# Two attention layers with experts, then linear attention with routed experts

A Trainium2 kernel in Tile, and a series of changes to it. Each change is traced through the code, then its result is given.

The kernel runs two softmax-attention layers beside a first expert layer, then linear attention beside a second expert layer, over 8192 tokens held as 16 groups of four 128-row tiles. In the second expert layer `send` scatters token rows into `xslot`, `routed` loads each tile's expert weights into `e_w` and scatters results into `back`, and `finish` combines `back` with the attention rows and stores `out`. Matmuls and transposes run on PE into PSUM banks of the tags `mm`, `tr` and `sc`, ScalarE and VectorE empty the banks, SP moves plain data and GpSimd issues the scatters. Data dependencies and slots are tracked automatically, with a few waits added by `after`. At the end `arrange` computes a list schedule from `needs` and fixes each engine's order by edges that carry no wait.

## The inputs

The reference program's inputs, by name, type and shape:

~~~text
L0_attn_x: float32 [32, 256, 128]
L0_attn_ln1_g: float32 [2, 128]
L0_attn_ln1_b: float32 [2, 128]
L0_attn_ln2_g: float32 [2, 128]
L0_attn_ln2_b: float32 [2, 128]
L0_attn_wq: float32 [2, 128, 128]
L0_attn_bq: float32 [2, 128]
L0_attn_wk: float32 [2, 128, 128]
L0_attn_bk: float32 [2, 128]
L0_attn_wv: float32 [2, 128, 128]
L0_attn_bv: float32 [2, 128]
L0_attn_wo: float32 [2, 128, 128]
L0_attn_w1: float32 [2, 128, 512]
L0_attn_b1: float32 [2, 512]
L0_attn_w2: float32 [2, 512, 128]
L0_ffn_router_w: float32 [64, 128]
L0_ffn_w_gate: float32 [64, 128, 96]
L0_ffn_w_up: float32 [64, 128, 96]
L0_ffn_w_down: float32 [64, 96, 128]
L0_ffn_ws_gate_up: float32 [128, 192]
L0_ffn_ws_down: float32 [96, 128]
L1_attn_Wq: float32 [128, 128]
L1_attn_bq: float32 [128]
L1_attn_Wk: float32 [2, 128, 128]
L1_attn_bk: float32 [2, 128]
L1_attn_Wv: float32 [2, 128, 128]
L1_attn_bv: float32 [2, 128]
L1_attn_Wo: float32 [128, 128]
L1_attn_bo: float32 [128]
L1_attn_ln_g: float32 [128]
L1_attn_ln_b: float32 [128]
L1_ffn_gate_w: float32 [128, 32]
L1_ffn_shared_gate_w: float32 [128, 256]
L1_ffn_shared_up_w: float32 [128, 256]
L1_ffn_shared_down_w: float32 [256, 128]
L1_ffn_routed_gate_w: float32 [32, 128, 256]
L1_ffn_routed_up_w: float32 [32, 128, 256]
L1_ffn_routed_down_w: float32 [32, 256, 128]
~~~

## The kernel

This version passes the check below. Parts that the changes do not touch are left out, as marked.

~~~python
import heapq
import math
from contextlib import ExitStack
import concourse.bass as bass
import concourse.tile as tile
from concourse import mybir
from concourse._compat import with_exitstack
F32 = mybir.dt.float32
I32 = mybir.dt.int32
U32 = mybir.dt.uint32
AF = mybir.ActivationFunctionType
ALU = mybir.AluOpType
AX = mybir.AxisListType
PSUM = bass.MemoryType.PSUM
DRAM = bass.MemoryType.DRAM
P = 128
BATCH, SEQ, D = 32, 256, 128
T = BATCH * SEQ
NT = T // P
GT = 4
NG = NT // GT
GW = GT * P
LAYERS, HEADS, DPH, FF0 = 2, 2, 64, 512
E0, K0, C0, F0 = 64, 8, 64, 96
E1, F1 = 32, 256
H1, D1, O1 = 16, 8, 2
S1 = 96
EPS = 1e-5
GELU = 1.702
GAP = {"PE": 0, "DVE": -80, "Activation": -110, "Pool": -25, "SP": 0}
FOLLOWS = {"_first": "_wf", "_first_work": "_wf", "_mid": "_wa", "_mid_work": "_wa", "_w1": "_w0", "_wk1": "_wk0"}
CONSTS = {"ident": P, "tri": P, "bmask": P, "bones": H1, "rotq": SEQ, "rotk": SEQ}
SMALL0 = {
    "attn": LAYERS * 4 * D, "w1": LAYERS * FF0, "w2": LAYERS * FF0, "g1": LAYERS, "b1": LAYERS,
    "g2": LAYERS, "b2": LAYERS, "bq": LAYERS, "bk": LAYERS, "bv": LAYERS, "fb": LAYERS * 4,
    "router": E0, "sgu": 2 * F0,
}
SMALL1 = {
    "wq": D, "wkv": 4 * D, "wo": D, "bq": 1, "lg": 1, "lb": 1, "router": E1,
    "sg": F1, "su": F1, "sd": F1,
}
def columns(sizes):
    at, out = 0, {}
    for name, n in sizes.items():
        out[name] = (at, at + n)
        at += n
    return out, at
@with_exitstack
def recurrent_kernel(ctx: ExitStack, tc: tile.TileContext, x, consts, small0, wsd, wgu, wd, small1, bias1, wr, out):
    nc = tc.nc
    vec, act, pool, pe, sp = nc.vector, nc.scalar, nc.gpsimd, nc.tensor, nc.sync
    def bcast(ap, axis, n):
        ap = ap.unsqueeze(axis)
        return ap.broadcast_to([n if i == axis else s for i, s in enumerate(ap.shape)])
    manual = []
    def after(ins, name, kind, reason):
        manual.append((ins.name, name))
        tc.add_manual_dep(ins, name, kind, reason=reason)
    keep = ctx.enter_context(tc.tile_pool(name="keep", bufs=1))
    dram = ctx.enter_context(tc.tile_pool(name="dram", bufs=1, space=DRAM))
    psum = ctx.enter_context(tc.tile_pool(name="psum", bufs=4, space=PSUM))
    def bank(tag="mm", bufs=2):
        return psum.tile([P, GW], F32, tag=tag, name=f"ps_{tag}", bufs=bufs)
    tab0 = dram.tile([T + P, D + E0], F32, name="tab0")
    sums0 = dram.tile([2 * (T + P), D], F32, name="sums0")
    moe0 = [sums0[i * (T + P) : (i + 1) * (T + P)] for i in range(2)]
    xslot = dram.tile([S1 * P, D + 1], F32, name="xslot")
    back = dram.tile([T + S1 * P, D], F32, name="back")
    moe1 = dram.tile([T, D], F32, name="moe1")
    def rows(ap, g):
        return ap[g * GW : (g + 1) * GW].rearrange("(t p) d -> p t d", p=P)
    s_rows = keep.tile([P, NT, D + 1], F32, name="s_rows")
# ... lines 73 to 75 left out
    con = keep.tile([P, n_cc], F32, name="con")
    def const(name):
        return con[:, cc[name][0] : cc[name][1]]
    ident = const("ident")
    half = keep.tile([P, 1], F32, name="half")
    vec.memset(half, 0.5)
    power = keep.tile([P, GT], F32, name="power")
    vec.memset(power, -0.5)
    def normed(wk, src, dst, on=pool):
        st = wk.tile([P, GT, 6], F32, name="bn_st")
        mv = wk.tile([P, GT, 2], F32, name="bn_mv", bufs=3)
        rs = wk.tile([P, 2, GT], F32, name="bn_rs", bufs=3)
# ... lines 88 to 106 left out
    def transposed(src):
        ps = bank("tr", 2)
        for j in range(GT):
            pe.transpose(ps[:, j * P : (j + 1) * P], src[:, j], ident)
        return ps
    order = mybir.DependencyInfo(mybir.DependencyClass.NoSync, mybir.DependencyReason.DATA)
    waits = mybir.DependencyInfo(mybir.DependencyClass.Sync, mybir.DependencyReason.DATA)
    INL = 6
    EARLY, TANH = 4, 8
# ... lines 116 to 118 left out
    def par1(name, at=0, n=None):
        a, b = s1[name]
        t, a, b = (at1["sw_c"], a - cut, b - cut) if a >= cut else (at1["sw_a"], a, b)
        return t[:, a + at : b if n is None else a + at + n]
    def room(pool_, gs):
        for g in gs:
            x_at[g] = pool_.tile([P, GT, D], F32, name=f"x_{g}")
            xt_at[g] = pool_.tile([P, GW], F32, name=f"xt_{g}")
            if g % 4 == 0:
                hots[g // 4] = pool_.tile([P, NT // 4, E1], F32, name=f"hot_{g // 4}")
    def hot_of(g):
        return hots[g // 4][:, g % 4 * GT : (g % 4 + 1) * GT]
    def begin1(pool_):
        t = at1["sw_c"] = pool_.tile([P, n_s1 - cut], F32, name="sw_c")
        sp.dma_start(t, small1[:, cut:])
        at1["rank"] = pool_.tile([P, NT], F32, name="rank")
        at1["before"] = pool_.tile([P, NG + 1, E1], F32, name="before")
        vec.memset(at1["before"][:, 0], 0.0)
        at1["ones"] = pool_.tile([P, P], F32, name="ones")
        vec.memset(at1["ones"], 1.0)
        at1["eiota"] = pool_.tile([P, E1], F32, name="eiota")
        pool.iota(at1["eiota"], [[-1, E1]], base=E1, channel_multiplier=0, allow_small_or_imprecise_dtypes=True)
        room(pool_, range(EARLY))
    works = []
    def work(n):
        return works[len(works) > 1 and n % 3 > 0]
    def route(g):
        wk = works[0] if g < EARLY else work(g)
        tl = slice(g * GT, (g + 1) * GT)
        gr = wk.tile([P, GT, D], F32, tag="gate", name="c_g")
        sp.dma_start(gr, rows(moe0[0], g))
        more = wk.tile([P, GT, D], F32, tag="chan", name="c_m")
# ... lines 151 to 162 left out
        xn = wk.tile([P, GT, D], F32, tag="tok", name="c_xn")
# ... lines 164 to 175 left out
        top = wk.tile([P, GT], F32, name="c_top", bufs=3)
# ... lines 177 to 180 left out
        which = wk.tile([P, GT], F32, name="c_fi")
        vec.tensor_reduce(which, hot, AX.X, ALU.max)
        vec.tensor_tensor(hot, bcast(at1["eiota"], 1, GT), bcast(which, 2, E1), ALU.is_equal)
        score = wk.tile([P, GT], F32, name="c_sc")
# ... lines 185 to 189 left out
        cum = wk.tile([P, GT, E1], F32, name="c_cum")
# ... lines 191 to 200 left out
        pos = wk.tile([P, GT, E1], F32, name="c_pos")
# ... lines 202 to 204 left out
    def shared1(g, home=None):
        wk = works[0] if g < EARLY else work(g)
        xt = xt_at[g]
        hs = wk.tile([P, 2, GW], F32, tag="wide", name="f_h", bufs=1)
# ... lines 209 to 230 left out
        ys = wk.tile([P, GT, D], F32, tag="out", name="f_y")
        act.activation(ys, ps.rearrange("p (t d) -> p t d", d=D), AF.Copy, scale=0.5 if home is None and g < TANH else 1.0)
        sp.dma_start(rows(moe1, g), ys)
        yield
    def run(*steps):
        steps = list(steps)
        while steps:
            for i in list(steps):
                if next(i, steps) is steps:
                    steps.remove(i)
                yield
    def drain(i):
        for _ in i:
            pass
    def rolling(steps, lag):
        live, n = [], 0
        while n < len(steps) or live:
            if n < len(steps):
                live.append(steps[n])
                n += 1
            for _ in range(lag):
                for i in list(live):
                    if next(i, live) is live:
                        live.remove(i)
                    yield
    def begin(g):
        yield from route(g)
        if g >= INL:
            yield from shared1(g)
    with ExitStack() as c0:
        w0 = c0.enter_context(tc.tile_pool(name="w0", bufs=1, side="right"))
        wk = c0.enter_context(tc.tile_pool(name="wk0", bufs=2, side="right"))
        ca, cf = ExitStack(), ExitStack()
        wa = ca.enter_context(tc.tile_pool(name="wa", bufs=2, side="right"))
        wf = cf.enter_context(tc.tile_pool(name="wf", bufs=2))
        zero = wf.tile([P, GT * (D + 1)], F32, name="zero", bufs=1)
        pool.memset(zero, 0.0)
        s0, n_s0 = columns(SMALL0)
        sw = w0.tile([P, n_s0], F32, name="sw0")
        sd = w0.tile([F0, D], F32, name="sd0")
        def fetch(g):
            xi = wf.tile([P, GT, D], F32, name="x_in", bufs=3)
            sp.dma_start(xi, rows(x, g))
            return xi
# ... lines 275 to 280 left out
        for i in range(2):
            sp.dma_start(moe0[i][T:], zero[:, :D])
        def par(name, at=0, n=None):
            a, b = s0[name]
            return sw[:, a + at : b if n is None else a + at + n]
        fold = w0.tile([P, LAYERS, 7], F32, name="fold")
        def fold_in():
            for l in range(LAYERS):
                ps = bank()
                for i in range(7):
                    w = par("attn", (4 * l + i) * D, D) if i < 3 else par("w1", l * FF0 + (i - 3) * P, P)
                    pe.matmul(ps[:, i : i + 1], w, par(("b1", "b2")[i >= 3], l, 1), start=True, stop=True)
                for i, name in enumerate(("bq", "bk", "bv")):
                    vec.tensor_tensor(fold[:, l, i : i + 1], ps[:, i : i + 1], par(name, l, 1), ALU.add)
                vec.tensor_tensor(fold[:, l, 3:], ps[:, 3:7], par("fb", 4 * l, 4), ALU.add)
                vec.tensor_scalar(fold[:, l, 3:], fold[:, l, 3:], GELU, None, ALU.mult)
                vec.tensor_scalar(par("attn", 4 * l * D, 3 * D), par("attn", 4 * l * D, 3 * D), par("g1", l, 1), None, ALU.mult)
                vec.tensor_scalar(par("w1", l * FF0, FF0), par("w1", l * FF0, FF0), par("g2", l, 1), None, ALU.mult)
            vec.tensor_scalar(par("w2"), par("w2"), 1.0 / GELU, None, ALU.mult)
            vec.tensor_scalar(sd, sd, 0.5, None, ALU.mult)
        iot = wf.tile([P, GW], F32, name="iot", bufs=1)
        for h in range(2):
            pool.iota(iot[h * E0 : (h + 1) * E0], [[-1, GW]], base=T - h * GW, channel_multiplier=0, allow_small_or_imprecise_dtypes=True)
        ciota = wf.tile([E0, C0], F32, name="ciota", bufs=1)
        pool.iota(ciota, [[1, C0]], base=0, channel_multiplier=0, allow_small_or_imprecise_dtypes=True)
        cand = wf.tile([P, NG // 4, C0], F32, name="cand", bufs=1)
        keys, lent, found = {}, {}, []
        def enter(g):
            xn = s_all[:, g * GT : (g + 1) * GT]
            xi = fetched.pop(g, None) or fetch(g)
            normed(wk, xi, xn)
            yield
            sp.dma_start(rows(tab0, g)[:, :, :D], xn)
            ps = transposed(xn)
            xt = wf.tile([P, GW], F32, name="xs", bufs=5)
            act.copy(xt, ps)
            lent[g] = xt
            yield
        def choose(p):
            sel = wf.tile([P, GT, 2, E0], F32, name="sel")
            for h in range(2):
# ... lines 322 to 327 left out
                nm = wf.tile([P, GT], F32, name="r_nm")
                vec.tensor_reduce(nm, lg3, AX.X, ALU.max, negate=True)
                ex = wf.tile([P, GT, E0], F32, name="r_ex")
                rep = wf.tile([P, GT, E0], F32, name="r_rep")
                m8 = wf.tile([P, GT, K0], F32, name="r_m8")
# ... lines 333 to 338 left out
                su = wf.tile([P, GT], F32, name="r_su")
# ... lines 340 to 343 left out
                wt = wf.tile([P, GT, E0], F32, name="r_wt")
# ... lines 345 to 351 left out
            if p % 2 == 0:
                keys[p // 2] = wf.tile([P, 2 * GW], F32, name="key", bufs=2)
# ... lines 354 to 357 left out
        def shared(g):
# ... lines 359 to 362 left out
            hs = wk.tile([F0, GW], F32, tag="h", name="s_h")
# ... lines 364 to 370 left out
            ys = wk.tile([P, GT, D], F32, tag="y", name="s_y")
# ... lines 372 to 374 left out
        def largest(dst, src):
            for r in range(C0 // 8):
                c8 = dst[:, r * 8 : (r + 1) * 8]
                vec.max(c8, src)
                found.append(vec.match_replace(out=src, in_to_replace=c8, in_values=src, imm_value=0.0))
                yield
        gidx = w0.tile([P, E0 // 2], I32, name="gidx")
        sidx = w0.tile([P, E0 // 2], I32, name="sidx")
        def places():
            top = wf.tile([P, C0], F32, name="top", bufs=1)
            yield from largest(top, cand.rearrange("p q c -> p (q c)"))
            both = wf.tile([E0, 2 * C0], F32, name="both", bufs=1)
# ... lines 387 to 390 left out
            first = wf.tile([E0, C0], F32, name="first", bufs=1)
            yield from largest(first, both)
            slot = wf.tile([E0, 2, C0], F32, name="slot", bufs=1)
# ... lines 394 to 405 left out
        def experts(q):
            wg = wk.tile([P, 4, 2 * F0], F32, name="e_wg")
            sp.dma_start(wg, wgu[:, 4 * q : 4 * q + 4])
            wdn = wk.tile([F0, 4, D], F32, name="e_wd")
            sp.dma_start(wdn, wd[:, 4 * q : 4 * q + 4])
            gx = wk.tile([P, 2, D + E0], F32, name="e_gx")
# ... lines 412 to 420 left out
            xg = wk.tile([P, 4 * C0], F32, name="e_xg")
# ... lines 422 to 430 left out
            hs = wk.tile([F0, 4 * C0], F32, tag="h", name="e_h")
# ... lines 432 to 443 left out
            ye = wk.tile([P, 2, D], F32, tag="y", name="e_y")
# ... lines 445 to 458 left out
        def norm_t(g, copy):
            xs = s_all[:, g * GT : (g + 1) * GT]
            z = wk.tile([P, GT, D], F32, name="z", bufs=4)
            normed(wk, xs, z)
            yield
            ps = transposed(z)
            xt = wk.tile([P, GW], F32, tag="xt", name="xt", bufs=4)
            copy(xt, ps)
            yield xt
        def project(g, l, got):
# ... lines 469 to 473 left out
            for i, rot in enumerate(("rotq", "rotk")):
                ps = bank()
                pe.matmul(ps, w[i], xt, start=True, stop=True)
                t = wa.tile([P, GW], F32, name=f"a_qk{i}", bufs=4)
# ... lines 478 to 486 left out
            v = wa.tile([P, GT, D], F32, name="a_v", bufs=4)
# ... lines 488 to 490 left out
        def softmax(gs, l, qkv, early):
            at = {}
            def scores(g, b):
# ... lines 494 to 503 left out
                nm = wa.tile([P, 4], F32, name="a_nm", bufs=4)
# ... lines 505 to 507 left out
            def exp(g, b, sc, nm):
                pr = wa.tile([P, 4, SEQ], F32, name="a_pr", bufs=3)
                su = wa.tile([P, 4], F32, name="a_su", bufs=4)
# ... lines 511 to 524 left out
            def turn(g, b, pr):
                pt = wa.tile([P, 2, HEADS, SEQ], F32, name="a_pt", bufs=2)
                for k in range(2):
                    pts = bank("tr", 2)
                    for n in range(4):
                        pe.transpose(pts[:, n * P : (n + 1) * P], pr[:, n, k * P : (k + 1) * P], ident)
                    act.copy(pt[:, k], pts.rearrange("p (h q) -> p h q", q=SEQ))
                return (pt,)
            def mix(g, b, pt):
# ... lines 534 to 541 left out
                if b == 0:
                    at[g] = wa.tile([P, GW], F32, name="a_at")
                act.activation(at[g][:, b * SEQ : (b + 1) * SEQ], av[:, :SEQ], AF.Identity, bias=fold[:, l, 2:3])
                return ()
            def add(g, b):
                if b == 0:
                    return None
                ps = bank()
                for j in range(GT):
                    pe.matmul(
                        ps[:, j * D : (j + 1) * D], at[g][:, j * P : (j + 1) * P], par("attn", (4 * l + 3) * D, D),
                        start=True, stop=True,
                    )
                xs = s_all[:, g * GT : (g + 1) * GT]
                vec.tensor_tensor(xs, ps.rearrange("p (t d) -> p t d", d=D), xs, ALU.add)
                return None
            stages = (scores, exp, turn, mix, add)
            items = [(g, b) for g in gs for b in range(2)]
            live = {}
            for t in range(len(items) + len(stages) - 1):
                for n in reversed(range(len(stages))):
                    if 0 <= t - n < len(items):
                        g, b = items[t - n]
                        live[g, b] = stages[n](g, b, *live.pop((g, b), ()))
                        yield
        def widen(xt, l, got, g):
            hs = []
            for f in range(4):
                ps = bank()
                pe.matmul(ps, par("w1", l * FF0 + f * P, P), xt, start=True, stop=True)
                h = wk.tile([P, GW], F32, name="m_h", bufs=12)
                act.activation(h, ps, AF.Silu, scale=GELU, bias=fold[:, l, 3 + f : 4 + f])
                hs.append(h)
                yield
            got[g] = hs
        def second_norm(g, got):
            for got[g] in norm_t(g, act.copy):
                yield
        def narrow(g, l, hs):
            ps = bank()
            for j in range(GT):
                for f in range(4):
                    pe.matmul(
                        ps[:, j * D : (j + 1) * D], hs[f][:, j * P : (j + 1) * P], par("w2", l * FF0 + f * D, D),
                        start=f == 0, stop=f == 3,
                    )
# ... lines 588 to 591 left out
            yield
        def run(*steps):
            steps = list(steps)
            while steps:
                for s in list(steps):
                    if next(s, steps) is steps:
                        steps.remove(s)
                    yield
        def drain(s):
            for _ in s:
                pass
        units = len(order_of)
        def unit(k):
            p, l = order_of[k]
            return (2 * p, 2 * p + 1), l
        qkv, wide, mid = {}, {}, {}
        def first(g):
            yield from enter(g)
            if g == 0:
                fold_in()
            yield from project(g, 0, qkv)
# ... lines 613 to 631 left out
        def front(k):
            for p in choosing.get(k, ()):
                gs = [g for g in (2 * p, 2 * p + 1) if g not in entered]
                entered.update(gs)
                yield from run(*(enter(g) for g in gs))
                yield from choose(p)
        def search(k):
            for q in searched.get(k, ()):
# ... lines 640 to 646 left out
                ):
                    after(fill.ins, found[-1].ins.name, waits, reason="not while loads are awaited")
                if q == NG // 4 - 1:
                    yield from places()
        def share(k):
            for p in choosing.get(k - 1, ()):
                for g in (2 * p, 2 * p + 1):
                    yield from shared(g)
        def some(steps, n):
            for _ in zip(range(n), steps):
                yield
        def chain(*steps):
            for i in steps:
                yield from i
        FIRST, working = 9, (3, 3, 3, 3, 2, 2)
        begun = rolling([begin(g) for g in range(NG)], 2)
        for k in range(units + 2):
            if k == 9:
                cf.close()
                works.append(ctx.enter_context(tc.tile_pool(name="first_work", bufs=1)))
                begin1(ctx.enter_context(tc.tile_pool(name="first", bufs=1)))
            if k == 16:
                ca.close()
                works.append(ctx.enter_context(tc.tile_pool(name="mid_work", bufs=2)))
                room(ctx.enter_context(tc.tile_pool(name="mid", bufs=1)), range(EARLY, 9))
# ... lines 672 to 681 left out
    w1p = ctx.enter_context(tc.tile_pool(name="w1", bufs=1))
    wk = ctx.enter_context(tc.tile_pool(name="wk1", bufs=2))
    t = at1["sw_a"] = w1p.tile([P, cut], F32, name="sw_a")
    sp.dma_start(t, small1[:, :cut])
    bias = w1p.tile([P, 5 * D], F32, name="bias1")
# ... lines 687 to 692 left out
    spare = w1p.tile([P, S1], F32, name="spare")
    pool.iota(spare, [[P, S1]], base=T + 1, channel_multiplier=1, allow_small_or_imprecise_dtypes=True)
    siota = w1p.tile([P, 1], F32, name="siota")
    pool.iota(siota, [[0, 1]], base=0, channel_multiplier=P, allow_small_or_imprecise_dtypes=True)
    drain(begun)
    dest = w1p.tile([P, NT], I32, name="dest")
    widx = w1p.tile([1, S1], I32, name="widx")
    pad = w1p.tile([P, E1], I32, name="pad")
    vec.tensor_scalar(pad, before[:, NG], float(P - 1), None, ALU.add)
    vec.tensor_scalar(pad, pad, 7, 7, ALU.logical_shift_right, ALU.logical_shift_left)
    padf = w1p.tile([P, E1], F32, name="padf")
    vec.tensor_copy(padf, pad)
    ends = w1p.tile([P, E1], F32, name="ends")
    vec.tensor_tensor_scan(ends, ones[:, :E1], padf, 0.0, ALU.mult, ALU.add)
    vec.tensor_tensor(padf, ends, padf, ALU.subtract)
    late = w1p.tile([S1, E1], F32, name="late")
    owner = w1p.tile([S1, 1], F32, name="owner")
    vec.tensor_scalar(late, ends[:S1], siota[:S1], None, ALU.is_le)
    vec.tensor_reduce(owner, late, AX.X, ALU.add)
    vec.tensor_scalar(owner, owner, float(E1 - 1), float(P), ALU.min, ALU.mult)
    diag = w1p.tile([S1, S1], F32, name="diag")
    vec.tensor_scalar(diag, ident[:S1, :S1], owner, None, ALU.mult)
    ps = bank()
    pe.matmul(ps[:1, :S1], ones[:S1, :1], diag, start=True, stop=True)
    vec.tensor_copy(widx, ps[:1, :S1])
    nq = 4
    for q in range(nq):
        tq = slice(q * NT // nq, (q + 1) * NT // nq)
        gq = slice(q * NG // nq, (q + 1) * NG // nq)
        vec.tensor_tensor(before[:, gq], before[:, gq], bcast(padf, 1, NG // nq), ALU.add)
        hq = hots[q].rearrange("p (g t) e -> p g t e", t=GT)
        for j in range(GT):
            vec.tensor_tensor(hq[:, :, j], hq[:, :, j], before[:, gq], ALU.mult)
        pos = w1p.tile([P, NT // nq], F32, name=f"pos{q}")
        vec.tensor_reduce(pos, hots[q], AX.X, ALU.add)
        vec.tensor_tensor(dest[:, tq], pos, rank[:, tq], ALU.add)
    sent, returned, last_norm = [], [], []
    def send():
        for t in range(NT):
            ins = pool.indirect_dma_start(
                out=xslot, out_offset=bass.IndirectOffsetOnAxis(ap=dest[:, t : t + 1], axis=0),
                in_=s_rows[:, t], in_offset=None,
            )
            if sent:
                tc.declare_no_dep(ins.ins, group="sent", reason="the rows are disjoint")
            tc.add_to_no_dep_group("sent", ins.ins)
            sent.append(ins)
            if last_norm:
                after(ins.ins, last_norm[-1].ins.name, order, reason="norms go before")
            yield
    def linear_attention(g):
# ... lines 744 to 746 left out
        qf = wk.tile([P, GW], F32, name="l_q")
        act.activation(qf, ps, AF.Silu, bias=par1("bq"))
        q2 = works[0].tile([P, GT, D], F32, tag="gate", name="l_q2").rearrange("p t d -> p (t d)")
# ... lines 750 to 754 left out
        norms = wk.tile([P, GT * (1 + O1) * H1], F32, name="l_n")
# ... lines 756 to 758 left out
        kf = wk.tile([P, GT, O1 * D], F32, name="l_k")
        vf = wk.tile([P, GT, O1 * D], F32, name="l_v")
# ... lines 761 to 774 left out
        k2 = work(g).tile([P, GT * O1 * H1, D1], F32, tag="wide", name="l_k2", bufs=1)
# ... lines 776 to 797 left out
        st = wk.tile([P, 2, D], F32, name="l_st")
# ... lines 799 to 803 left out
        o = works[1].tile([P, GT, D], F32, tag="tok", name="l_o")
# ... lines 805 to 809 left out
        last_norm.append(normed(wk, o, o, vec))
        next(later, None)
        yield
        ps = transposed(o)
        ot = works[0].tile([P, GW], F32, tag="chan", name="l_ot")
        act.activation(ot, ps, AF.Identity, bias=par1("lb"), scale=par1("lg"))
        yield
        ps = bank()
        for j in range(GT):
            pe.matmul(ps[:, j * D : (j + 1) * D], ot[:, j * P : (j + 1) * P], par1("wo"), start=True, stop=True)
        assert len(sent) >= (g + 1) * GT
        vec.tensor_tensor(
            s_all[:, g * GT : (g + 1) * GT], ps.rearrange("p (t d) -> p t d", d=D), bcast(bias[:, 4 * D :], 1, GT), ALU.add
        )
        yield
    def routed():
        def widened(at, xt):
            wt = wk.tile([P, 3 * F1], F32, name="e_w", bufs=6)
            row = nc.values_load(
                widx[:, at : at + 1], engines={mybir.EngineType.SP}, min_val=0, max_val=(E1 - 1) * P,
                skip_runtime_bounds_check_because="the owner is held at E1 - 1",
            )
            sp.dma_start(wt, wr[bass.ds(row, P)])
            ps = bank("sc", 4)
            for c in range(4):
                pe.matmul(ps[:, c * P : (c + 1) * P], wt[:, c * P : (c + 1) * P], xt, start=True, stop=True)
            hs = wk.tile([P, F1], F32, name="e_hs", bufs=3)
            act.activation(hs, ps[:, :F1], AF.Silu)
            vec.tensor_tensor(hs, hs, ps[:, F1:], ALU.mult)
            return wt, hs
        def returns(wt, hs, ys, to):
            yp = bank()
            for c in range(2):
                pe.matmul(
                    yp[:, :D], hs[:, c * P : (c + 1) * P], wt[:, 2 * F1 + c * D : 2 * F1 + (c + 1) * D],
                    start=c == 0, stop=c == 1,
                )
            act.copy(ys, yp[:, :D])
            ins = pool.indirect_dma_start(
                out=back, out_offset=bass.IndirectOffsetOnAxis(ap=to, axis=0), in_=ys, in_offset=None,
            )
            if returned:
                tc.declare_no_dep(ins.ins, group="returned", reason="the rows are disjoint")
            tc.add_to_no_dep_group("returned", ins.ins)
            returned.append(ins)
        behind = None
        for i in range(S1 // GT):
            xg = wk.tile([P, GT, D + 1], F32, name="e_x", bufs=2)
            ins = sp.dma_start(xg, rows(xslot, i))
            for d in sent[-8:]:
                after(ins.ins, d.ins.name, waits, reason="reads what all the scatters wrote")
            ps = transposed(xg[:, :, :D])
            to = wk.tile([P, GT], F32, name="e_to")
            toi = wk.tile([P, GT], I32, name="e_toi", bufs=6)
            vec.tensor_scalar(to, xg[:, :, D], 0.0, None, ALU.is_equal)
            vec.tensor_tensor(to, to, spare[:, i * GT : (i + 1) * GT], ALU.mult)
            vec.scalar_tensor_tensor(toi, to, -1.0, xg[:, :, D], ALU.add, ALU.add)
            xt = works[1].tile([P, GW], F32, tag="chan", name="e_xt")
            act.copy(xt, ps)
            ys = works[1].tile([P, GT, D], F32, tag="out", name="e_ys")
            yield
            for j in range(GT):
                ahead = widened(i * GT + j, xt[:, j * P : (j + 1) * P])
                if behind:
                    returns(*behind)
                behind = (*ahead, ys[:, j], toi[:, j : j + 1])
                yield
        returns(*behind)
        yield
    def finish(g):
        tl = slice(g * GT, (g + 1) * GT)
        tag = ("gate", "tok", "chan", "out")[g % 4]
        gr = work(g // 4 + g).tile([P, GT, D], F32, tag=tag, name="f_g")
        ins = sp.dma_start(gr, rows(back, g))
        for d in returned[-8:]:
            after(ins.ins, d.ins.name, waits, reason="reads what all the scatters wrote")
        ps = bank("sc", 4)
        pe.matmul(ps, ident, xt_at[g], start=True, stop=False)
        pe.matmul(ps, ident, gr.rearrange("p t d -> p (t d)"), start=False, stop=True)
        act.activation(gr, ps.rearrange("p (t d) -> p t d", d=D), AF.Silu)
        yield
        vec.tensor_tensor(gr, gr, s_all[:, tl], ALU.mult)
        vec.tensor_tensor(gr, gr, x_at[g], ALU.add)
        sp.dma_start(rows(out, g), gr)
        yield
    sending, routing = send(), routed()
    attending = rolling([linear_attention(g) for g in range(NG - 1)], 3)
    while len(sent) < NT:
        next(sending, None)
        next(attending, None)
    drain(sending)
    drain(run(attending, routing))
    rest = rolling([linear_attention(g) for g in range(NG - 1, NG)], 3)
    drain(run(rest, rolling([finish(g) for g in range(NG)], 1)))
    def arrange():
        ins = [i for i in nc.cur_bb.bb.instructions if type(i).__name__[:4] == "Inst" and str(i.engine)[11:] in GAP]
        of, slots = {}, {}
        for t in tc.tiles:
            if t.tag is not None:
                slots.setdefault(t.tag, []).append(t.name)
                of[t.name] = t.tag, t.tag_meta.bufs
        named = {i.name: k for k, i in enumerate(ins)}
        needs = [{} for _ in ins]
        users, reads, writes = {}, {}, {}
        load, loaded = None, []
        for k, i in enumerate(ins):
            eng = str(i.engine)[11:]
            seen = []
            for w, aps in ((False, i.ins), (True, i.outs)):
                for a in aps:
                    a = getattr(a, "bass_ap", None)
# ... lines 921 to 933 left out
            def hits(r, q):
                return r[0] < q[1] and q[0] < r[1] and r[2] < q[3] and q[2] < r[3]
# ... lines 936 to 943 left out
            for name in dict.fromkeys(name for _, name, _ in seen):
                if name.startswith("ps_"):
                    for j in reversed(users.get(name, ())):
                        if ins[j].engine == i.engine:
                            needs[k].setdefault(j, False)
                            break
                users.setdefault(name, []).append(k)
            for w, name, r in seen:
                if w:
                    inside = lambda q: r[0] <= q[0] and q[1] <= r[1] and r[2] <= q[2] and q[3] <= r[3]
                    both = name.startswith(("xslot", "back", "sums0"))
                    for d in (reads, writes):
                        d[name] = [x for x in d.get(name, ()) if both or not inside(x[1])]
                    writes.setdefault(name, []).append((k, r))
                else:
                    reads.setdefault(name, []).append((k, r))
            needs[k].pop(k, None)
            if i.opcode == "TensorLoad":
                load = k
                if len(loaded) > 2:
                    needs[k].setdefault(loaded[-3], False)
            elif i.opcode == "DMACopy" and load is not None and eng == "SP":
                needs[k][load] = True
                loaded.append(k)
                load = None
        for a, b in manual:
            needs[named[a]].setdefault(named[b], True)
        last = {}
        for tag, names in slots.items():
            names = [n for n in names if n in users]
            bufs = of[names[0]][1] if names else 1
            for j, n in enumerate(names):
                if j:
                    for u in users[n]:
                        needs[u].setdefault(users[names[j - 1]][0], False)
                if j >= bufs:
                    for u in set(users[n]):
                        for v in users[names[j - bufs]]:
                            needs[u][v] = True
            last[tag] = [v for n in names[-bufs:] for v in users[n]]
        for new, old in FOLLOWS.items():
            olds = {v for t, l in last.items() if t.rsplit("_", 1)[0].endswith(old) for v in l}
            for tag, names in slots.items():
                if tag.rsplit("_", 1)[0].endswith(new) and names[0] in of:
                    for n in names[: of[names[0]][1]]:
                        for u in users.get(n, ()):
                            for v in olds:
                                needs[u][v] = True
        def cost(i):
            eng = str(i.engine)[11:]
            aps = [a.bass_ap for a in [*i.outs, *i.ins] if getattr(a, "bass_ap", None) is not None]
            n = [a.ap[0][1] for a in aps]
            cols = [math.prod(m for _, m in list(a.ap)[1:]) for a in aps]
            c = max(cols, default=0)
            if eng == "PE":
                if i.is_transpose:
                    return 113, 177, 0
                c = 2 * max(cols[0] * 2 / 2.4 + 2, min(cols[2], P) / P * 115, 28)
                if cols[0] == GW:
                    c += 30
                if i.tile_size != (P, P):
                    c *= 0.58 if i.tile_size[0] == DPH else 0.5
                return c, 177, 0
            if i.opcode == "DMACopy":
                size = 4 * n[0] * cols[0]
                if eng == "SP":
                    return 60, 1640 + size / (290.0 if size > 1e5 else 60.0), size / 320.0
                add = "sums0" in aps[0].tensor.name
                return 1920 if add else 1330, 2200 if add else 1250, 440
            if eng == "SP":
                return 270, 0, 0
            if eng == "Pool":
                if i.opcode == "TensorTensor":
                    d = 1052 if cols[0] == GT and "power" in aps[2].tensor.name else 200 + 2 * c
                else:
                    d = 260 + 2.3 * c
            elif eng == "DVE":
                f = {"Reciprocal": 6.3, "TensorScalarPtr": 0.95}.get(i.opcode, 1.05)
                d = 140 + f * c + (68 if i.opcode == "MatchReplace" else 0)
            else:
                d = 190 + 0.78 * c + (200 if len(i.outs) > 1 else 0) + (95 if i.opcode == "Activation" and i.func == AF.Identity and c > P else 0)
            return d + GAP[eng], 10 - GAP[eng], 0
        wait_of = [len(d) for d in needs]
        then = [[] for _ in ins]
        for k, d in enumerate(needs):
            for j, full in d.items():
                then[j].append((k, full))
        eng_of = [str(i.engine)[11:] for i in ins]
        costs = [cost(i) for i in ins]
        whole = (P, P)
        tiling = [i.tile_size if e == "PE" else None for i, e in zip(ins, eng_of)]
        sets = {AF.Exp: 0, AF.Tanh: 0, AF.Silu: 1, AF.Sqrt: 2}
        tables = [sets.get(i.func) if e == "Activation" and i.opcode == "Activation" else None for i, e in zip(ins, eng_of)]
        def listed(rank, forth):
            wait = list(wait_of) if forth else [len(t) for t in then]
            ready, free = [0.0] * len(ins), {e: 0.0 for e in GAP}
            soon, now = {e: [] for e in GAP}, {e: [] for e in GAP}
            mode, table, moved = whole, None, 0.0
            begin, line = [0.0] * len(ins), []
            for k, n in enumerate(wait):
                if n == 0:
                    heapq.heappush(soon[eng_of[k]], (0.0, rank[k], k))
            for _ in ins:
                s, e = 1e18, None
                for f in GAP:
                    while soon[f] and soon[f][0][0] <= free[f]:
                        _, r, k = heapq.heappop(soon[f])
                        heapq.heappush(now[f], (r, k))
                    t = free[f] if now[f] else soon[f][0][0] if soon[f] else 1e18
                    if t < s:
                        s, e = t, f
                while soon[e] and soon[e][0][0] <= s:
                    _, r, k = heapq.heappop(soon[e])
                    heapq.heappush(now[e], (r, k))
                r, k = heapq.heappop(now[e])
                if e == "PE" and tiling[k] != mode and now[e]:
                    near = [x for x in now[e] if tiling[x[1]] == mode and x[0] < r + 1000.0]
                    if near:
                        x = min(near)
                        now[e].remove(x)
                        now[e].append((r, k))
                        heapq.heapify(now[e])
                        k = x[1]
                c, more, moves = costs[k]
                if e == "PE":
                    if tiling[k] != mode:
                        s += (94 if mode == whole else 200) if forth else (200 if mode == whole else 94)
                        mode = tiling[k]
                elif tables[k] is not None and tables[k] != table:
                    s, table = s + 1283, tables[k]
                begin[k] = s
                line.append(k)
                free[e] = s + c
                if forth:
                    end = s + c + more
                    if moves:
                        moved = max(moved, s + c + 1300) + moves
# ... lines 1081 to 1089 left out
                else:
                    for j, full in needs[k].items():
# ... lines 1092 to 1099 left out
                        if wait[j] == 0:
                            heapq.heappush(soon[to], (ready[j], rank[j], j))
            return max(free.values()), begin, line
        total, begin, best = listed(list(range(len(ins))), True)
        for n in range(6):
            _, back_at, _ = listed([-b - c[0] for b, c in zip(begin, costs)], False)
            t, begin, line = listed([-b - c[0] for b, c in zip(back_at, costs)], True)
            if t < total:
                total, best = t, line
        fixed, loose = {e: [] for e in GAP}, {e: [] for e in GAP}
        for k in best:
            i, e = ins[k], eng_of[k]
            free_to_swap = i.opcode == "DMACopy" and i.outs[0].bass_ap.tensor.name.startswith(("xslot", "back"))
            for b in fixed[e] if free_to_swap else fixed[e] + loose[e]:
                tc.add_manual_dep(i, b, order, reason="the order of a list schedule")
            if free_to_swap:
                loose[e].append(i.name)
            else:
                fixed[e], loose[e] = [i.name], []
        return total
    arrange()
_OUTS = [((BATCH, SEQ, D), "float32")]
def _constants():
    import numpy as np
    f = np.float32
    freqs = f(2.0) ** np.linspace(0.0, np.log2(5.0), 16, dtype=f)
    rad = (np.arange(1, SEQ + 1, dtype=f)[:, None] * freqs * f(np.pi)).astype(f)
    sign = np.where(np.arange(32) % 2 == 0, f(-1), f(1))
    rot = np.ones((SEQ, DPH), f)
    rot[:, :32] = np.tile(np.sin(rad), (1, 2)) + sign * np.tile(np.cos(rad), (1, 2))
    rot = np.tile(rot.T, (HEADS, 1))
    i = np.arange(P)
    parts = {
        "ident": np.eye(P, dtype=f),
        "tri": (i[:, None] < i[None, :]).astype(f),
        "bmask": (i[:, None] // D1 == i[None, :] // D1) * f(1.0 / SEQ**O1),
        "bones": (i[:, None] // D1 == np.arange(H1)[None, :]).astype(f),
        "rotq": rot / f(np.sqrt(DPH)),
        "rotk": rot,
    }
    return np.concatenate([parts[k].reshape(P, n) for k, n in CONSTS.items()], axis=1).astype(f)
def _laid_out(a):
    import numpy as np
    def by_row(w):
        return w.reshape(-1, P, w.shape[-1]).transpose(1, 0, 2).reshape(P, -1)
    def col(v):
        return np.ascontiguousarray(v.reshape(-1, P).T)
# ... lines 1147 to 1172 left out
def kernel(**inputs):
# ... lines 1174 to 1180 left out
    for name, a in _laid_out({k: _np.asarray(v) for k, v in inputs.items()}).items():
        a = _np.ascontiguousarray(a)
        arrays[f"in_{name}_dram"] = a
        args.append(nc.dram_tensor(f"in_{name}_dram", a.shape, _mybir.dt.from_np(a.dtype), kind="ExternalInput").ap())
    for i, (shape, dtype) in enumerate(_OUTS):
        dt = _mybir.dt.from_np(_np.dtype(dtype))
        args.append(nc.dram_tensor(f"out_{i}_dram", shape, dt, kind="ExternalOutput").ap())
# ... lines 1188 to 1194 left out
~~~

## The check

Each version is built for the chip and then run in the instruction-level simulator with its race detector on. The run must end, and the outputs must be finite and agree with the reference within bounds. A version can fail by a data race (a PSUM bank conflict among them), a semaphore race, a deadlock, NaN or inf, wrong values, a read of memory that it has not written, or a refusal by the build. The simulator fills memory that was never written with NaN and refuses most reads of bytes that still belong to an earlier tile. Tile gives a tile its slot at its first write; tiles of one tag take their slots in the order in which the code first writes them, while other ready work may be reordered; a deadlock over slots is found when the kernel is built.

## Change 1, to the kernel above

~~~diff
--- before.py
+++ after.py
@@ -25,6 +25,7 @@
 E1, F1 = 32, 256
 H1, D1, O1 = 16, 8, 2
 S1 = 96
+USUAL = 84
 EPS = 1e-5
 GELU = 1.702
 GAP = {"PE": 0, "DVE": -80, "Activation": -110, "Pool": -25, "SP": 0}
@@ -715,6 +716,8 @@
     ps = bank()
     pe.matmul(ps[:1, :S1], ones[:S1, :1], diag, start=True, stop=True)
     vec.tensor_copy(widx, ps[:1, :S1])
+    tiles = w1p.tile([1, 1], I32, name="tiles")
+    vec.tensor_copy(tiles, ends[:1, E1 - 1 :])
     nq = 4
     for q in range(nq):
         tq = slice(q * NT // nq, (q + 1) * NT // nq)
@@ -822,7 +825,7 @@
             s_all[:, g * GT : (g + 1) * GT], ps.rearrange("p (t d) -> p t d", d=D), bcast(bias[:, 4 * D :], 1, GT), ALU.add
         )
         yield
-    def routed():
+    def routed(first, last):
         def widened(at, xt):
             wt = wk.tile([P, 3 * F1], F32, name="e_w", bufs=6)
             row = nc.values_load(
@@ -848,15 +851,15 @@
             ins = pool.indirect_dma_start(
                 out=back, out_offset=bass.IndirectOffsetOnAxis(ap=to, axis=0), in_=ys, in_offset=None,
             )
-            if returned:
-                tc.declare_no_dep(ins.ins, group="returned", reason="the rows are disjoint")
-            tc.add_to_no_dep_group("returned", ins.ins)
+            if first == 0 and returned or first and len(returned) > first:
+                tc.declare_no_dep(ins.ins, group=f"returned{first}", reason="the rows are disjoint")
+            tc.add_to_no_dep_group(f"returned{first}", ins.ins)
             returned.append(ins)
         behind = None
-        for i in range(S1 // GT):
+        for i in range(first // GT, last // GT):
             xg = wk.tile([P, GT, D + 1], F32, name="e_x", bufs=2)
             ins = sp.dma_start(xg, rows(xslot, i))
-            for d in sent[-8:]:
+            for d in sent[-8:] if first == 0 else ():
                 after(ins.ins, d.ins.name, waits, reason="reads what all the scatters wrote")
             ps = transposed(xg[:, :, :D])
             to = wk.tile([P, GT], F32, name="e_to")
@@ -881,8 +884,6 @@
         tag = ("gate", "tok", "chan", "out")[g % 4]
         gr = work(g // 4 + g).tile([P, GT, D], F32, tag=tag, name="f_g")
         ins = sp.dma_start(gr, rows(back, g))
-        for d in returned[-8:]:
-            after(ins.ins, d.ins.name, waits, reason="reads what all the scatters wrote")
         ps = bank("sc", 4)
         pe.matmul(ps, ident, xt_at[g], start=True, stop=False)
         pe.matmul(ps, ident, gr.rearrange("p t d -> p (t d)"), start=False, stop=True)
@@ -892,15 +893,6 @@
         vec.tensor_tensor(gr, gr, x_at[g], ALU.add)
         sp.dma_start(rows(out, g), gr)
         yield
-    sending, routing = send(), routed()
-    attending = rolling([linear_attention(g) for g in range(NG - 1)], 3)
-    while len(sent) < NT:
-        next(sending, None)
-        next(attending, None)
-    drain(sending)
-    drain(run(attending, routing))
-    rest = rolling([linear_attention(g) for g in range(NG - 1, NG)], 3)
-    drain(run(rest, rolling([finish(g) for g in range(NG)], 1)))
     def arrange():
         ins = [i for i in nc.cur_bb.bb.instructions if type(i).__name__[:4] == "Inst" and str(i.engine)[11:] in GAP]
         of, slots = {}, {}
@@ -958,7 +950,7 @@
                 else:
                     reads.setdefault(name, []).append((k, r))
             needs[k].pop(k, None)
-            if i.opcode == "TensorLoad":
+            if i.opcode == "TensorLoad" and eng == "SP" and i.ins[0].bass_ap.tensor.name.startswith("widx"):
                 load = k
                 if len(loaded) > 2:
                     needs[k].setdefault(loaded[-3], False)
@@ -967,7 +959,8 @@
                 loaded.append(k)
                 load = None
         for a, b in manual:
-            needs[named[a]].setdefault(named[b], True)
+            if a in named:
+                needs[named[a]].setdefault(named[b], True)
         last = {}
         for tag, names in slots.items():
             names = [n for n in names if n in users]
@@ -995,6 +988,8 @@
             n = [a.ap[0][1] for a in aps]
             cols = [math.prod(m for _, m in list(a.ap)[1:]) for a in aps]
             c = max(cols, default=0)
+            if eng != "SP" and i.opcode in ("TensorLoad", "RegisterAlu"):
+                return 300, 50, 0
             if eng == "PE":
                 if i.is_transpose:
                     return 113, 177, 0
@@ -1031,7 +1026,7 @@
         eng_of = [str(i.engine)[11:] for i in ins]
         costs = [cost(i) for i in ins]
         whole = (P, P)
-        tiling = [i.tile_size if e == "PE" else None for i, e in zip(ins, eng_of)]
+        tiling = [getattr(i, "tile_size", whole) if e == "PE" else None for i, e in zip(ins, eng_of)]
         sets = {AF.Exp: 0, AF.Tanh: 0, AF.Silu: 1, AF.Sqrt: 2}
         tables = [sets.get(i.func) if e == "Activation" and i.opcode == "Activation" else None for i, e in zip(ins, eng_of)]
         def listed(rank, forth):
@@ -1117,6 +1112,23 @@
             else:
                 fixed[e], loose[e] = [i.name], []
         return total
+    sending, routing = send(), routed(0, USUAL)
+    attending = rolling([linear_attention(g) for g in range(NG - 1)], 3)
+    while len(sent) < NT:
+        next(sending, None)
+        next(attending, None)
+    drain(sending)
+    drain(run(attending, routing))
+    rest = rolling([linear_attention(g) for g in range(NG - 1, NG)], 3)
+    drain(rest)
+    count = nc.values_load(
+        tiles, min_val=0, max_val=S1 * P, skip_runtime_bounds_check_because="no more than a tile of padding for each expert",
+    )
+    arrange()
+    with tc.If(count > USUAL * P):
+        drain(routed(USUAL, S1))
+        arrange()
+    drain(rolling([finish(g) for g in range(NG)], 1))
     arrange()
 _OUTS = [((BATCH, SEQ, D), "float32")]
 def _constants():
~~~

The change runs `routed` over the first `USUAL` tiles, puts the remaining tiles under `tc.If(count > USUAL * P)`, drops the explicit waits in `finish`, and calls `arrange()` three times. Two things are to be checked: whether the order edges that the last `arrange()` draws over `nc.cur_bb` agree with the first call's and with the conditional block, and whether `finish` reads `back` only after every scatter has landed.

The first `arrange()` chains all work ahead of the block, engine by engine, with `tc.add_manual_dep`. Those edges never enter `manual`, so `needs` in the last call lacks them, while `ins` takes the whole of `nc.cur_bb` again, now with `finish`. Ranks are then measured from another end: each `finish(g)` reads `back`, behind all 84 scatters, but only group g of `s_all`. With two 512-column matmuls of 887 ns a group, expert work moves some 25 µs ahead of attention group 14, against 230 ns for one expert matmul. PE receives a second, different chain, and both stay in force.

Where one chain has x before y and the other y before x, neither starts. The `returns` matmuls behind them are the last readers of `e_w`. SP fills its six slots; the next `sp.dma_start(wt, wr[bass.ds(row, P)])` needs a slot that only such a matmul frees, and that matmul waits on the pair. The circle is closed.

The loads of `back` belong to no no-dep group, so no dependency of their own is removed, and they likely stay behind every scatter. That place likely holds but is never reached.

Verdict: it deadlocks.

Result: the version deadlocked.

~~~text
DeadlockException: Deadlock detected!
Tile e_w_12246 (needed by I-12250, InstDMACopy from kernel.py::835) is waiting for a slot of tag 'e_w' (without tag= or offset=, a tile's tag is its name) of pool 'wk1' (bufs=6); all of that tag's slots are held by e_w_12055, e_w_12075, e_w_12113, e_w_12137, e_w_12189, e_w_12218.
If the tiles on a line above must be live at the same time, raise bufs= for their tag or give some of them another tag.
  line 1201, in kernel: with _tile.TileContext(nc) as tc:
~~~

## Change 2, to the kernel above

~~~diff
--- before.py
+++ after.py
@@ -569,8 +569,11 @@
             for f in range(4):
                 ps = bank()
                 pe.matmul(ps, par("w1", l * FF0 + f * P, P), xt, start=True, stop=True)
+                z = wk.tile([P, GW], F32, name="m_z", bufs=2)
+                act.activation(z, ps, AF.Identity, bias=fold[:, l, 3 + f : 4 + f])
                 h = wk.tile([P, GW], F32, name="m_h", bufs=12)
-                act.activation(h, ps, AF.Silu, scale=GELU, bias=fold[:, l, 3 + f : 4 + f])
+                act.activation(h, z, AF.Tanh, scale=0.851)
+                vec.scalar_tensor_tensor(h, h, 1.0, z, ALU.add, ALU.mult)
                 hs.append(h)
                 yield
             got[g] = hs
~~~

The change replaces the `AF.Silu` activation in `widen` by a biased copy into `m_z`, an `AF.Tanh` of it, and a `scalar_tensor_tensor` forming `(h + 1) * z`. Two things are to be checked: whether the factors that `fold_in` puts into `fold[:, l, 3:]` and `par("w2")` are those the new expression needs, and whether the two slots of `m_z` fit in `wk0` and are released in time.

`fold_in` forms `ps[:, 3:7]` plus `fb`, call it b, and then multiplies `fold[:, l, 3:]` by `GELU`, so the stored bias is 1.702·b. It also multiplies `par("w2")` by `1.0 / GELU`, about 0.5875. These suit a Silu of 1.702·x + 1.702·b, which leaves a factor 1.702 in `m_h` for `w2` to cancel.

The new first step is `AF.Identity` with no scale, so z is x + 1.702·b where x + b is meant: 0.702·b too much in every hidden unit. Next, tanh(0.851·z) + 1 equals 2·sigmoid(1.702·z), so `m_h` holds 2·z·sigmoid(1.702·z). That needs 0.5 in `w2`; with 0.5875 the product is 1.175 times what is meant. Both factors in `fold_in` are unchanged by the diff, so both errors enter the rows that `narrow` produces, in both layers.

A slot of `m_z` is 512 × 4 = 2 KiB per partition, two of them 4 KiB. The tanh and the `scalar_tensor_tensor` of the same pass are its only readers, so the third z waits for nothing later than itself. The slots turn over; the values that pass through them are wrong.

Verdict: it gives wrong values.

Result: the version gave wrong values.

~~~text
output 0 (32, 256, 128): relative error 5.577e-01 (under 2e-2 is asked for); farthest at (11, 166, 9): -354.5606689453125 for -55.11367416381836
~~~

## Change 3, to the kernel above

~~~diff
--- before.py
+++ after.py
@@ -25,6 +25,7 @@
 E1, F1 = 32, 256
 H1, D1, O1 = 16, 8, 2
 S1 = 96
+USUAL = 84
 EPS = 1e-5
 GELU = 1.702
 GAP = {"PE": 0, "DVE": -80, "Activation": -110, "Pool": -25, "SP": 0}
@@ -715,6 +716,8 @@
     ps = bank()
     pe.matmul(ps[:1, :S1], ones[:S1, :1], diag, start=True, stop=True)
     vec.tensor_copy(widx, ps[:1, :S1])
+    tiles = w1p.tile([1, 1], I32, name="tiles")
+    vec.tensor_copy(tiles, ends[:1, E1 - 1 :])
     nq = 4
     for q in range(nq):
         tq = slice(q * NT // nq, (q + 1) * NT // nq)
@@ -822,7 +825,7 @@
             s_all[:, g * GT : (g + 1) * GT], ps.rearrange("p (t d) -> p t d", d=D), bcast(bias[:, 4 * D :], 1, GT), ALU.add
         )
         yield
-    def routed():
+    def routed(first, last):
         def widened(at, xt):
             wt = wk.tile([P, 3 * F1], F32, name="e_w", bufs=6)
             row = nc.values_load(
@@ -848,15 +851,15 @@
             ins = pool.indirect_dma_start(
                 out=back, out_offset=bass.IndirectOffsetOnAxis(ap=to, axis=0), in_=ys, in_offset=None,
             )
-            if returned:
-                tc.declare_no_dep(ins.ins, group="returned", reason="the rows are disjoint")
-            tc.add_to_no_dep_group("returned", ins.ins)
+            if first == 0 and returned or first and len(returned) > first:
+                tc.declare_no_dep(ins.ins, group=f"returned{first}", reason="the rows are disjoint")
+            tc.add_to_no_dep_group(f"returned{first}", ins.ins)
             returned.append(ins)
         behind = None
-        for i in range(S1 // GT):
+        for i in range(first // GT, last // GT):
             xg = wk.tile([P, GT, D + 1], F32, name="e_x", bufs=2)
             ins = sp.dma_start(xg, rows(xslot, i))
-            for d in sent[-8:]:
+            for d in sent[-8:] if first == 0 else ():
                 after(ins.ins, d.ins.name, waits, reason="reads what all the scatters wrote")
             ps = transposed(xg[:, :, :D])
             to = wk.tile([P, GT], F32, name="e_to")
@@ -881,8 +884,6 @@
         tag = ("gate", "tok", "chan", "out")[g % 4]
         gr = work(g // 4 + g).tile([P, GT, D], F32, tag=tag, name="f_g")
         ins = sp.dma_start(gr, rows(back, g))
-        for d in returned[-8:]:
-            after(ins.ins, d.ins.name, waits, reason="reads what all the scatters wrote")
         ps = bank("sc", 4)
         pe.matmul(ps, ident, xt_at[g], start=True, stop=False)
         pe.matmul(ps, ident, gr.rearrange("p t d -> p (t d)"), start=False, stop=True)
@@ -892,17 +893,11 @@
         vec.tensor_tensor(gr, gr, x_at[g], ALU.add)
         sp.dma_start(rows(out, g), gr)
         yield
-    sending, routing = send(), routed()
-    attending = rolling([linear_attention(g) for g in range(NG - 1)], 3)
-    while len(sent) < NT:
-        next(sending, None)
-        next(attending, None)
-    drain(sending)
-    drain(run(attending, routing))
-    rest = rolling([linear_attention(g) for g in range(NG - 1, NG)], 3)
-    drain(run(rest, rolling([finish(g) for g in range(NG)], 1)))
-    def arrange():
-        ins = [i for i in nc.cur_bb.bb.instructions if type(i).__name__[:4] == "Inst" and str(i.engine)[11:] in GAP]
+    ends_of = {}
+    def arrange(first=True):
+        all_ins = list(nc.cur_bb.bb.instructions)
+        whens = [k for k, i in enumerate(all_ins) if type(i).__name__ == "BassTileConditionalBlock"]
+        ins = [i for i in all_ins[whens[-1] + 1 if whens else 0 :] if type(i).__name__[:4] == "Inst" and str(i.engine)[11:] in GAP]
         of, slots = {}, {}
         for t in tc.tiles:
             if t.tag is not None:
@@ -958,7 +953,7 @@
                 else:
                     reads.setdefault(name, []).append((k, r))
             needs[k].pop(k, None)
-            if i.opcode == "TensorLoad":
+            if i.opcode == "TensorLoad" and eng == "SP" and i.ins[0].bass_ap.tensor.name.startswith("widx"):
                 load = k
                 if len(loaded) > 2:
                     needs[k].setdefault(loaded[-3], False)
@@ -967,7 +962,8 @@
                 loaded.append(k)
                 load = None
         for a, b in manual:
-            needs[named[a]].setdefault(named[b], True)
+            if a in named:
+                needs[named[a]].setdefault(named[b], True)
         last = {}
         for tag, names in slots.items():
             names = [n for n in names if n in users]
@@ -995,6 +991,8 @@
             n = [a.ap[0][1] for a in aps]
             cols = [math.prod(m for _, m in list(a.ap)[1:]) for a in aps]
             c = max(cols, default=0)
+            if eng != "SP" and i.opcode in ("TensorLoad", "RegisterAlu"):
+                return 300, 50, 0
             if eng == "PE":
                 if i.is_transpose:
                     return 113, 177, 0
@@ -1031,7 +1029,7 @@
         eng_of = [str(i.engine)[11:] for i in ins]
         costs = [cost(i) for i in ins]
         whole = (P, P)
-        tiling = [i.tile_size if e == "PE" else None for i, e in zip(ins, eng_of)]
+        tiling = [getattr(i, "tile_size", whole) if e == "PE" else None for i, e in zip(ins, eng_of)]
         sets = {AF.Exp: 0, AF.Tanh: 0, AF.Silu: 1, AF.Sqrt: 2}
         tables = [sets.get(i.func) if e == "Activation" and i.opcode == "Activation" else None for i, e in zip(ins, eng_of)]
         def listed(rank, forth):
@@ -1107,6 +1105,12 @@
             if t < total:
                 total, best = t, line
         fixed, loose = {e: [] for e in GAP}, {e: [] for e in GAP}
+        if whens:
+            when = all_ins[whens[-1]]
+            for e in GAP:
+                for b in ends_of[e]:
+                    tc.add_manual_dep(when, b, order, reason="the order of a list schedule")
+                fixed[e] = [when.name]
         for k in best:
             i, e = ins[k], eng_of[k]
             free_to_swap = i.opcode == "DMACopy" and i.outs[0].bass_ap.tensor.name.startswith(("xslot", "back"))
@@ -1116,7 +1120,26 @@
                 loose[e].append(i.name)
             else:
                 fixed[e], loose[e] = [i.name], []
+        if not whens and first:
+            ends_of.update({e: fixed[e] + loose[e] for e in GAP})
         return total
+    sending, routing = send(), routed(0, USUAL)
+    attending = rolling([linear_attention(g) for g in range(NG - 1)], 3)
+    while len(sent) < NT:
+        next(sending, None)
+        next(attending, None)
+    drain(sending)
+    drain(run(attending, routing))
+    rest = rolling([linear_attention(g) for g in range(NG - 1, NG)], 3)
+    drain(rest)
+    count = nc.values_load(
+        tiles, min_val=0, max_val=S1 * P, skip_runtime_bounds_check_because="no more than a tile of padding for each expert",
+    )
+    arrange()
+    with tc.If(count > USUAL * P):
+        drain(routed(USUAL, S1))
+        arrange(False)
+    drain(rolling([finish(g) for g in range(NG)], 1))
     arrange()
 _OUTS = [((BATCH, SEQ, D), "float32")]
 def _constants():
~~~

The change runs `routed` over `USUAL` tiles, puts the rest under `tc.If`, drops the waits in `finish`, and lets `arrange` order only instructions after the last conditional block, linked through `ends_of`. Two things are to be checked: whether `finish` reads `back` only after the scatters of both `routed` calls, and whether the edges into and out of the conditional block form no cycle with tile dependencies and slots.

Every scatter names `back` as its output, and `declare_no_dep` names only scatters against scatters of one group. The load `sp.dma_start(gr, rows(back, g))` belongs to no group, so its own direct dependency on an earlier writer stands, and likely the order behind the others with it; the same holds for the second call's loads of `xslot`, which get no `after`. In the second call the first scatter meets `len(returned) > first` as 84 > 84, false, and so is not loosened against the first 84. The conditional block is scheduled as a unit, and `finish` follows it. If the block is skipped, `ends` is at most 84 × 128, so all tokens lie in the first 84 tiles.

The first `arrange()` sees no block and stores each engine's last names in `ends_of`. `arrange(False)` orders the body alone and leaves `ends_of` untouched. The last call takes `all_ins[whens[-1] + 1 ...]`, puts the block behind `ends_of` and starts each chain with `fixed[e] = [when.name]`.

Thus each instruction is listed once, and edges between the three parts run in program order. Inside a part, `needs` holds the users of tile j − `bufs` before tile j; for `e_w` that is six back. A slot that a later part takes over from an earlier one belonged to a tile whose readers all stand in that earlier part, so no circle forms.

Verdict: it passes the check.

Result: the version passed the check.

## Change 4, to the kernel above

~~~diff
--- before.py
+++ after.py
@@ -997,12 +997,9 @@
             c = max(cols, default=0)
             if eng == "PE":
                 if i.is_transpose:
-                    return 113, 177, 0
-                c = 2 * max(cols[0] * 2 / 2.4 + 2, min(cols[2], P) / P * 115, 28)
-                if cols[0] == GW:
-                    c += 30
-                if i.tile_size != (P, P):
-                    c *= 0.58 if i.tile_size[0] == DPH else 0.5
+                    return 109, 177, 0
+                c = 2 * max(cols[0] * 2 / 2.4 + 2, min(cols[2], P) / P * 111, 28)
+                c /= 1 if i.tile_size == (P, P) else 2
                 return c, 177, 0
             if i.opcode == "DMACopy":
                 size = 4 * n[0] * cols[0]
~~~

The change alters the PE costs in `cost`: slightly lower transpose and weight-load figures, no surcharge for `GW` columns, and one halving for every smaller `tile_size`. Two things are to be checked: whether these costs reach only the ranks and times in `listed`, and whether any order that `listed` then returns still respects `needs`, including the slot order of each tag, so that the edges of `arrange` can be met.

`cost` returns a triple, and the diff changes only its first number for PE: a transpose falls from 113 to 109, a 128-column matmul from 230 to 222, a 512-column one from 887 to about 857, and a `DPH` tile takes 0.5 in place of 0.58. The second and third numbers stay 177 and 0. `needs` is complete before `cost` is defined, and `wait_of` and `then` are built from `needs` alone. The triple reaches the times kept in `listed`, the ranks and `total`, and through them the order chosen.

In `listed` an instruction starts in a heap only at `n == 0`, and the backward branch pushes one only at `wait[j] == 0`. Times and ranks choose among ready instructions; they do not make one ready. Every result is therefore an order that respects `needs`, whichever of the seven has the smallest `total`.

`needs` carries the slot rules: all users of `names[j - bufs]` before any user of tile j, the first user of tile j − 1 before tile j, and code order among PE users of one `ps_` tile, which keeps accumulation groups in sequence. The edges of `arrange` follow that order, so the slots can be granted and the values depend on the same data.

Verdict: it passes the check.

Result: the version passed the check.

## Change 5, on top of change 3

~~~diff
--- before.py
+++ after.py
@@ -1053,15 +1053,7 @@
                 while soon[e] and soon[e][0][0] <= s:
                     _, r, k = heapq.heappop(soon[e])
                     heapq.heappush(now[e], (r, k))
-                r, k = heapq.heappop(now[e])
-                if e == "PE" and tiling[k] != mode and now[e]:
-                    near = [x for x in now[e] if tiling[x[1]] == mode and x[0] < r + 1000.0]
-                    if near:
-                        x = min(near)
-                        now[e].remove(x)
-                        now[e].append((r, k))
-                        heapq.heapify(now[e])
-                        k = x[1]
+                _, k = heapq.heappop(now[e])
                 c, more, moves = costs[k]
                 if e == "PE":
                     if tiling[k] != mode:
~~~

The change removes from `listed` the preference for a ready PE instruction of the current `tiling` mode, so the lowest-ranked ready instruction is always taken. Two things are to be checked: whether every instruction popped from `now[e]` has all its `needs` already listed, and whether the resulting PE order, fixed by `arrange` as edges, can be met together with the slots of the PSUM and SBUF tags.

`wait` starts from the counts in `needs`, and an instruction enters `soon[e]` at the start only with `n == 0`. It moves to `now[e]` from `soon[e]` alone, when its ready time has come. The deleted lines exchanged the lowest-ranked member of `now["PE"]` for another member of the same heap. Both choices are ready instructions, so `_, k = heapq.heappop(now[e])` takes one whose `needs` are all listed. `mode` is still updated, and a change of tile size still costs 94 or 200, so only times and the choice among ready work differ.

The PE order is again consistent with `needs`, which names the slot rules: users of `names[j - bufs]` come before users of tile j, with 2 banks for `mm`, 2 for `tr`, 4 for `sc` and 6 slots for `e_w`. PE users of one `ps_` tile keep their code order, so `start` and `stop` groups stay whole.

Within one call all engines' edges come from one list `best`, so they run forward in that list together with the slot rules. The three parts remain joined through `ends_of` and `when`, and each instruction is still ordered by one call. No edge points backward, and every slot is freed by earlier work.

Verdict: it passes the check.

Result: the version passed the check.

## Change 6, to the kernel above

~~~diff
--- before.py
+++ after.py
@@ -293,10 +293,9 @@
                 for i, name in enumerate(("bq", "bk", "bv")):
                     vec.tensor_tensor(fold[:, l, i : i + 1], ps[:, i : i + 1], par(name, l, 1), ALU.add)
                 vec.tensor_tensor(fold[:, l, 3:], ps[:, 3:7], par("fb", 4 * l, 4), ALU.add)
-                vec.tensor_scalar(fold[:, l, 3:], fold[:, l, 3:], GELU, None, ALU.mult)
                 vec.tensor_scalar(par("attn", 4 * l * D, 3 * D), par("attn", 4 * l * D, 3 * D), par("g1", l, 1), None, ALU.mult)
                 vec.tensor_scalar(par("w1", l * FF0, FF0), par("w1", l * FF0, FF0), par("g2", l, 1), None, ALU.mult)
-            vec.tensor_scalar(par("w2"), par("w2"), 1.0 / GELU, None, ALU.mult)
+            vec.tensor_scalar(par("w2"), par("w2"), 0.5, None, ALU.mult)
             vec.tensor_scalar(sd, sd, 0.5, None, ALU.mult)
         iot = wf.tile([P, GW], F32, name="iot", bufs=1)
         for h in range(2):
~~~

The change stops multiplying `fold[:, l, 3:]` by `GELU` in `fold_in` and scales `par("w2")` by 0.5 in place of `1.0 / GELU`. Two things are to be checked: whether the bias in `fold[:, l, 3:]` has the scale that the activation in `widen` expects beside `scale=GELU`, and whether the factor in `par("w2")` cancels the one that the activation leaves in `m_h`.

`widen` is untouched: `act.activation(h, ps, AF.Silu, scale=GELU, bias=fold[:, l, 3 + f : 4 + f])`. The Trainium skill's page on ScalarE's activation LUTs gives an ACTIVATE as func(scale · in + bias), so the scale applies to `ps` alone and the bias is added as stored. With x from `ps` and b from `fb` and the folded shift, the intended argument is 1.702·(x + b), which needs 1.702·b in `fold[:, l, 3:]`. The line that made it so is gone. The argument becomes 1.702·x + b, short by 0.702·b in every hidden unit.

For the second place, Silu(a) is a·sigmoid(a). With a = 1.702·u the tile `m_h` holds 1.702·u·sigmoid(1.702·u), so `w2` must carry 1/1.702, about 0.5875. It now carries 0.5, and the product in `narrow` is 0.851 of what is meant.

The factor 0.5 belongs to a form that leaves a factor 2 in `m_h`; Silu leaves 1.702. Both errors act in both layers, and `narrow` multiplies those hidden values by `par("w2", ...)`. The block's contribution is about 15 percent too small and shifted by the bias error, so the output leaves the bounds.

Verdict: it gives wrong values.

Result: the version gave wrong values.

~~~text
output 0 (32, 256, 128): relative error 3.801e-01 (under 2e-2 is asked for); farthest at (17, 30, 71): 55.550899505615234 for 279.1482849121094
~~~
